# Mamba state-space block followed by top-2 mixture-of-experts feed-forward layer

A Trainium2 kernel in raw Bass, and a series of changes to it. Each change is traced through the code, then its result is given.

The kernel walks NT chunks of 512 tokens, each in NQ = CH * NF = 16 steps of NR = 4 slices. In a step ACT writes a decay into `psH[:, r, :]`, Pool writes the input term into `X`, DVE scans over time in place in `psH` and multiplies the state by `C4` back into `X`, and PE sums `X` into `psY`; `dA_ready`, `bx_ready`, `scan_done`, `hc_ready` and `y_acc` order them. After each step of an even chunk ACT copies the last column of each `psH` bank into `carry`, from which the next chunk's scans start. Projections, normalisation, routing and a shared feed-forward network are fitted between the steps by `PE_STEPS`, `ACT_STEPS` and `DVE_STEPS`, with `psP` as a two-bank ring counted by `p_full` and `p_free`, and SP moves rows through `xr`, `rep`, `ob` and DRAM. A later stage runs the routed rows through the experts block by block, and a last stage adds everything up, normalises and stores the output.

## The inputs

The reference program's inputs, by name, type and shape:

~~~text
L0_attn_x: float32 [4, 1024, 256]
L0_attn_norm_scale: float32 [256]
L0_attn_w_in: float32 [256, 1024]
L0_attn_conv_w: float32 [4, 1, 512]
L0_attn_conv_b: float32 [512]
L0_attn_A_log: float32 [512, 16]
L0_attn_D: float32 [512]
L0_attn_w_xproj: float32 [512, 48]
L0_attn_w_dt: float32 [16, 512]
L0_attn_b_dt: float32 [512]
L0_attn_w_out: float32 [512, 256]
L0_ffn_norm_weight: float32 [256]
L0_ffn_router_w: float32 [8, 256]
L0_ffn_sw1: float32 [256, 1024]
L0_ffn_sb1: float32 [1024]
L0_ffn_sw2: float32 [1024, 256]
L0_ffn_sb2: float32 [256]
L0_ffn_ew1: float32 [8, 256, 1024]
L0_ffn_eb1: float32 [8, 1024]
L0_ffn_ew2: float32 [8, 1024, 256]
L0_ffn_eb2: float32 [8, 256]
~~~

## The kernel

This version passes the check below. Parts that the changes do not touch are left out, as marked.

~~~python
from contextlib import ExitStack
import concourse.bass as bass
from concourse import mybir
ALU = mybir.AluOpType
ACT = mybir.ActivationFunctionType
F32 = mybir.dt.float32
I32 = mybir.dt.int32
U32 = mybir.dt.uint32
AX_X = mybir.AxisListType.X
ds = bass.ds
P = 128
TC = 512
NSUB = TC // P
class Chain:
    def __init__(self, eng, sem):
        self.eng, self.sem, self.before, self.n = eng, sem, 0, 0
    def start(self, before):
        self.before, self.n = before, 0
    def done(self, instruction):
        instruction.then_inc(self.sem, 1)
        self.n += 1
        return self
    def wait(self):
        self.eng.wait_ge(self.sem, self.before + self.n)
def build(nc, x, norm_scale, w_in, conv_w, conv_b, A_log, D_skip, w_xproj, w_dt, b_dt, w_out,
          norm_weight, router_w, sw1, sb1, sw2, sb2, ew1, eb1, ew2, eb2, out):
    NB, L, D = x.shape
    T = NB * L
    NT = T // TC
    HALVES = L // TC
    NSUBS = T // P
    DI = w_in.shape[1] // 2
    CH = DI // P
    N = A_log.shape[1]
    R = w_dt.shape[0]
    K = conv_w.shape[0]
    DC = D // P
    E, H = eb1.shape
    HC = H // P
    O = ew2.shape[2]
    TOPK = 2
    MC = 2 * CH
    NR = 4
    GJ = P // NR
    NF = N * GJ // P
    NG = N // NF
    NQ = CH * NF
    assert HALVES == 2 and D == O
    REGION = T + P
    NBLK = (TOPK * T + E * (P - 1)) // P
    SPARE = NBLK - TOPK * T // P
    ROWS = E * REGION + SPARE * P
    xt = x.rearrange("b l d -> (b l) d")
    ot = out.rearrange("b l d -> (b l) d")
    bc_dram = nc.dram_tensor("bc_dram", [2, 2 * N, TC], F32).ap()
    ud_dram = nc.dram_tensor("ud_dram", [2, CH, P, 2, TC], F32).ap()
    acc_dram = nc.dram_tensor("acc_dram", [T, O], F32).ap()
    ROW = D + 4
    rows_dram = nc.dram_tensor("rows_dram", [ROWS, ROW], F32).ap()
    CON = T + 2
    con_dram = nc.dram_tensor("con_dram", [TOPK * CON, O], F32).ap()
# ... lines 62 to 74 left out
    with ExitStack() as whole:
        def sem(name):
            return whole.enter_context(nc.semaphore(name))
        def alloc(ctx):
            return lambda name, shape, dt=F32: ctx.enter_context(nc.sbuf_tensor(name, shape, dt))
# ... lines 80 to 100 left out
        SE = NSUB * E
# ... lines 102 to 124 left out
        psH = whole.enter_context(nc.psum_tensor("psH", [P, NR, TC], F32))
        psA = whole.enter_context(nc.psum_tensor("psA", [P, 2, TC], F32))
        psP = whole.enter_context(nc.psum_tensor("psP", [P, 2, TC], F32))
        psY, psS = psA[:, 0, :], psA[:, 1, :]
        def vec(name, i=0):
            a = vec_at[name] + i
            return vecs[:, a:a + 1]
        half = E * HC * O // 2
        rep = big[:, 0:half].rearrange("p (a w r t) -> p a w r t", a=2, w=2, r=NR)
        NX = 4
        X = big[:, half:].rearrange("p (n r t) -> p n r t", n=NX, r=NR)
# ... lines 136 to 278 left out
        PE_STEPS = {0: ([("D", 2, 0)], [("D", 3, 0), ("N", 5, -2), ("U", 7, -2)]),
# ... lines 280 to 294 left out
        PE_FIRST = [("T", 0), ("T", 1), ("I", 0), ("I", 1), ("C", 0), ("I", 2), ("C", 1), ("I", 3), ("C", 2), ("C", 3),
                    ("X", 0), ("D", 0), ("D", 1)]
        LAST = ([("N", 5, NT - 2), ("O", 0, NT - 1), ("O", 1, NT - 1), ("U", 7, NT - 2), ("N", 6, NT - 2), ("N", 7, NT - 2)] +
                [(use, i, NT - 1) for use, i in [("R", 0), ("R", 1), ("L", 0), ("U", 0), ("U", 1), ("N", 0), ("P", 0)]] +
                [(use, i + d, NT - 1) for i in range(1, 7) for use, d in (("U", 1), ("N", 0))] + [("N", 7, NT - 1)])
        def pe_step(k, n):
            parts = tuple([(use, i, k + d) for use, i, d in part if 0 <= k + d < NT] for part in PE_STEPS[n])
            if k == 0 and n == 0:
                parts[1].extend([("I", CH, 0), ("I", CH + 1, 0)])
            if k == 0 and n == 1:
                parts = ([("I", CH + 2, 0)], [("I", CH + 3, 0)] + parts[0] + parts[1])
            if k >= NT:
                parts = ([], LAST if (k, n) == (NT, 0) else [])
            return parts
        ORDER = [(0, use) for use in PE_FIRST]
        for k in range(NT + 2):
            for n in range(NQ):
                for part in pe_step(k, n):
                    ORDER += [(t, (use, i)) for use, i, t in part if use != "N"]
        PLACE = {at: i for i, at in enumerate(ORDER)}
        USES = len(ORDER)
        assert len(PLACE) == USES
        def bank_of(k, use):
            return PLACE[k, use] % 2
        def pwait(eng, k, use):
            eng.wait_ge(p_full, PLACE[k, use] + 1)
            return psP[:, bank_of(k, use), :]
        def evacuated(eng, k, *uses):
            for use in uses:
                eng.wait_ge(p_free[bank_of(k, use)], PLACE[k, use] // 2 + 1)
        def products(Q, r):
            return Q * NR + r + 1
        def summed(Q):
            return Q + 1
        def settled(eng):
            eng.sem_inc(s_passed, 1)
        def after(eng, sem, count):
            if not isinstance(count, int) or count > 0:
                eng.wait_ge(sem, count)
        def stage1_over(eng):
            for i in range(2):
                eng.wait_ge(p_free[i], (USES + 1 - i) // 2)
        def stage3_over(eng):
            for i in range(2):
                eng.wait_ge(eo_out[i], 16 * ((NBLK + 1 - i) // 2))
        W1_DMAS = 4
        SETUP2 = 8
        PAIRS = HC // 2
        PER_HALF = PAIRS
        UPS = 2 * PAIRS
        SCATTERS = 16 * TOPK * NSUB
        @block.gpsimd
        def _(pool):
# ... lines 348 to 366 left out
            def input_chunk(k, c):
                g, j = k * CH + c, c % 2
                pool.wait_ge(sp_act, 6 * (g // 2) + 6)
                evacuated(pool, k, ("D", c))
                nc.gpsimd.tensor_tensor(spe[:, j], spe[:, j], ud[:, j, 0], ALU.subtract).then_inc(sp_pool, 1)
                nc.gpsimd.tensor_tensor(spr[:, j], spr[:, j], ud[:, j, 1], ALU.add).then_inc(sp_pool, 1)
                pool.wait_ge(sp_pool, 3 * g + 2)
                nc.gpsimd.tensor_tensor(ud[:, j, 0], spr[:, j], spe[:, j], ALU.add).then_inc(sp_pool, 1)
                pool.wait_ge(sp_pool, 3 * g + 3)
                pool.wait_ge(xs_ready, k + 1)
                nc.gpsimd.tensor_tensor(ud[:, j, 1], ud[:, j, 0], xs[:, k % 2, c], ALU.mult).then_inc(u_ready, 1)
            def input_step(k, q):
                c, f = q // NF, q % NF
# ... lines 380 to 384 left out
                if Q >= NX:
                    pool.wait_ge(y_acc, summed(Q - NX))
                nc.gpsimd.tensor_tensor(X[:, Q % NX], rep[:, g % 2, 1],
                                        B4[:, f:f + 1, :].broadcast_to([P, NR, TC]),
# ... lines 389 to 417 left out
            def place(k):
# ... lines 419 to 425 left out
                nc.gpsimd.tensor_copy(slots_now[:], pick[:, :, :, 0]).then_inc(rows_ready, 1)
            def scatter(k, part):
                pool.wait_ge(rows_ready, k + 1)
                pool.wait_ge(nrm_ready, 2 * k + 2)
# ... lines 430 to 435 left out
            SCATTER_AT = {4: 0, 5: 1, 6: 2, 8: 3}
# ... lines 437 to 443 left out
            nc.gpsimd.tensor_tensor(rstd1[:, NSUB:], rstd1[:, NSUB:], less_half[:, NSUB:],
                                    ALU.pow).then_inc(s_rstd, 1)
            pool.wait_ge(u_ready, 1)
            pool.sem_inc(sp_pool, 3)
            input_chunk(0, 1)
# ... lines 449 to 464 left out
            for k in (NT - 2, NT - 1):
# ... lines 466 to 468 left out
                if k == NT - 2:
                    pool.wait_ge(y_acc, NT * NQ)
                    nc.gpsimd.memset(zero[:], 0.0).then_inc(s_base, 1)
                    roots(NT - 1)
                    choose(NT - 1)
            def hand_out(i, par):
                pool.wait_ge(eo_ready, i + 1)
                settled(pool)
                nc.gpsimd.indirect_dma_start(
                    out=con_dram, out_offset=bass.IndirectOffsetOnAxis(ap=dest[:, par, :], axis=0),
                    in_=eo[:, par, :], in_offset=None).then_inc(eo_out[par], 16)
            def one_pass(t):
                for par in range(2):
                    hand_out(t * 2 + par, par)
# ... lines 483 to 490 left out
        def _(sp):
# ... lines 492 to 504 left out
            def store_bc(k):
                evacuated(sp, k, ("X", 0))
                sp.dma_start(bc_dram[k % 2], proj[R:R + 2 * N, :]).then_inc(bcw_done, 16)
            def load_b(k, f):
                sp.wait_ge(bcw_done, 16 * (k + 1))
                after(sp, bx_ready, (k - 1) * NQ + NQ - NF + f + 1)
                for i in range(NG):
                    row = i * NF + f
                    sp.dma_start(B4[i * GJ:(i + 1) * GJ, f, :],
                                 bc_dram[k % 2][row:row + 1, :].broadcast_to([GJ, TC])).then_inc(b_here[f], 16)
            def load_c(k, f):
                sp.wait_ge(bcw_done, 16 * (k + 1))
                if k:
                    sp.wait_ge(hc_ready, products(k * NQ - NF + f, NR - 1))
                for i in range(NG):
                    row = N + i * NF + f
                    sp.dma_start(C4[i * GJ:(i + 1) * GJ, f, :],
                                 bc_dram[k % 2][row:row + 1, :].broadcast_to([GJ, TC])).then_inc(c_here[f], 16)
            def store_ud(k, c):
                sp.wait_ge(u_ready, k * CH + c + 1)
                sp.dma_start(ud_dram[k % 2, c], ud[:, c % 2]).then_inc(ud_out[c % 2], 16)
            def load_rep(k, c):
                g = k * CH + c
                sp.wait_ge(ud_out[c % 2], 16 * (g // 2 + 1))
                after(sp, bx_ready, (g - 2) * NF + NF)
                after(sp, dA_ready, ((g - 2) * NF + NF) * NR)
                src = ud_dram[k % 2, c].rearrange("(r j) w t -> j w r t", j=GJ)
                for i in range(NG):
                    sp.dma_start(rep[i * GJ:(i + 1) * GJ, g % 2], src).then_inc(rep_here[g % 2], 16)
            def rows_of(k):
                return x_rows[:, k * NSUB:(k + 1) * NSUB, :]
            def load_xr(k):
                pwait(sp, k - 1, ("T", DC - 1))
                sp.dma_start(xr[:], rows_of(k)).then_inc(xr_here, 16)
            def load_x(k):
                if k >= 2:
                    sp.wait_ge(scattered, SCATTERS * (k - 1))
                    sp.wait_ge(acc_done, 4 * (k - 1))
                sp.dma_start(xrow[:, k % 2, :, 0:D], rows_of(k)).then_inc(x_here[k % 2], 16)
            def store_acc(k, h):
                sp.wait_ge(acc_done, 4 * k + 2 * h + 2)
                to = acc_dram[k * TC + h * 2 * P:k * TC + (h + 1) * 2 * P, :]
                sp.dma_start(to.rearrange("(s p) d -> p s d", p=P), ob[:]).then_inc(acc_out, 16)
            load_xr(1)
            store_bc(0)
            for f in range(NF):
                load_b(0, f)
            store_ud(0, 0)
            sp.wait_ge(s_bn, NSUBS - NSUB)
            load_rep(0, 0)
            load_c(0, 0)
            store_ud(0, 1)
            for f in range(1, NF):
                load_c(0, f)
            load_rep(0, 1)
            sp.dma_start(sw1_s[:], sw1.rearrange("(c p) n -> p c n", p=P)).then_inc(s_w2, 16)
            sp.dma_start(sw2_s[:], sw2.rearrange("(c p) n -> p c n", p=P)).then_inc(s_w2, 16)
            sp.dma_start(sb2_s[:], sb2.rearrange("(a n) -> a n", a=1)).then_inc(s_w2, 16)
            for k in range(NT):
                if k:
                    load_rep(k, 1)
                if k + 2 < NT:
                    load_xr(k + 2)
                store_ud(k, 2)
                if k >= 2:
                    store_acc(k - 2, 1)
                load_rep(k, 2)
                store_ud(k, 3)
                load_x(k)
                load_rep(k, 3)
                if k + 1 < NT:
                    store_bc(k + 1)
                    load_b(k + 1, 0)
                    store_ud(k + 1, 0)
                    load_rep(k + 1, 0)
                    load_b(k + 1, 1)
                    load_c(k + 1, 0)
                    store_ud(k + 1, 1)
                    load_b(k + 1, 2)
                    load_c(k + 1, 1)
                    load_b(k + 1, 3)
                    load_c(k + 1, 2)
                if k:
                    store_acc(k - 1, 0)
                if k + 1 < NT:
                    load_c(k + 1, 3)
            sp.wait_ge(y_acc, NT * NQ)
            for e in range(E):
                sp.dma_start(ew2_s[:, e], ew2[e].rearrange("(c p) n -> p c n", p=P)).then_inc(s_w3, 16)
            sp.dma_start(eb2_s[:], eb2.rearrange("(a e) n -> a e n", a=1).broadcast_to([P, E, O])).then_inc(s_eb2, 16)
            store_acc(NT - 2, 1)
            sp.wait_ge(s_base, 1)
            for i in range(SPARE):
# ... lines 598 to 600 left out
            up_rows = ew1.rearrange("e (c p) n -> p e c n", p=P)
            def load_up(i, par):
                e = sp.value_load(block_exp[0:1, ds(i, 1)], min_val=0, max_val=E - 1)
                after(sp, A_done, i * 2 - 2 if not isinstance(i, int) or i >= 2 else 0)
                sp.dma_start(ew1_s[:, par:par + 1], up_rows[:, ds(e, 1)]).then_inc(up_here[par], 16)
            for i in range(2):
                load_up(i, i)
            store_acc(NT - 1, 0)
            with sp.Fori(0, E) as e:
                row = sp.value_load(tail_row[0:1, ds(e, 1)], min_val=0, max_val=(E - 1) * REGION + T)
                sp.dma_start(rows_dram[ds(row, P), :], zero[:]).then_inc(zeroed, 16)
            sp.wait_ge(zeroed, 16 * (SPARE + E))
            sp.wait_ge(scattered, SCATTERS * NT)
            def load_block(i, par):
                row = sp.value_load(block_row[0:1, ds(i, 1)], min_val=0, max_val=ROWS - P)
                sp.dma_start(xb[:, par, :], rows_dram[ds(row, P), :]).then_inc(xb_here[par], 16)
            for i in range(2):
                load_block(i, i)
            store_acc(NT - 1, 1)
            for i in range(2):
                sp.wait_ge(T_done, i + 1)
                sp.wait_ge(meta_done, i + 1)
                load_block(i + 2, i)
                if i == 0:
                    load_up(2, 0)
            def one_pass(t):
                for par in range(2):
                    i = t * 2 + par
                    load_up(i + 3, 1 - par)
                    sp.wait_ge(T_done, i + 3)
                    sp.wait_ge(meta_done, i + 3)
                    load_block(i + 4, par)
            one_pass(0)
            sp.wait_ge(acc_out, 16 * 2 * NT)
            acc_rows = acc_dram.rearrange("(t p) d -> p t d", p=P)
            assert NBLK // 2 - 2 == NSUBS + 1
            with sp.Fori(1, NBLK // 2 - 2) as t:
                one_pass(t)
                sp.dma_start(xall[:, ds(t - 1, 1)], acc_rows[:, ds(t - 1, 1)]).then_inc(x_back, 16)
            load_up(NBLK - 2, 1)
            sp.wait_ge(T_done, NBLK - 2)
            sp.wait_ge(meta_done, NBLK - 2)
            load_block(NBLK - 1, 0)
            load_up(NBLK - 1, 0)
            stage3_over(sp)
            for k in range(NT):
                for j in range(TOPK):
                    rows = con_dram[2 + j * CON + k * TC:2 + j * CON + (k + 1) * TC, :]
                    sp.dma_start(con[:, k, j], rows.rearrange("(s p) d -> p s d", p=P)).then_inc(con_here[k], 16)
            for k in range(NT):
                sp.wait_ge(fin_ready, k + 1)
                sp.dma_start(ot.rearrange("(t p) d -> p t d", p=P)[:, k * NSUB:(k + 1) * NSUB, :],
                             xall[:, k * NSUB:(k + 1) * NSUB, :]).then_inc(out_done, 16)
            sp.wait_ge(out_done, 16 * NT)
        @block.scalar
        def _(act):
# ... lines 657 to 664 left out
            def read(k, use, out_, func, rows=P, **kw):
                src = pwait(act, k, use)[0:rows, :]
                nc.scalar.activation(out_, src, func, **kw).then_inc(p_free[bank_of(k, use)], 1)
# ... lines 668 to 675 left out
            def read_rows(k, d):
                read(k, ("T", d), xnT[:, d, :], ACT.Copy, scale=vec("norm_scale", d))
# ... lines 678 to 695 left out
            def read_conv(k, c):
                if c == 0 and k >= 2:
                    act.wait_ge(u_ready, (k - 1) * CH)
                    act.wait_ge(y_acc, (k - 1) * NQ)
                read(k, ("C", c), xs[:, k % 2, c, :], ACT.Identity, bias=vec("conv_b", c))
            def log_and_exp():
                act.preload_act_table_set("natural_log_exp_and_others")
            def silu_xs(k):
                evacuated(act, k, ("C", CH - 2), ("C", CH - 1))
                nc.scalar.activation(xs[:, k % 2], xs[:, k % 2], ACT.Silu).then_inc(xs_ready, 1)
                log_and_exp()
            def silu_gate(k):
                evacuated(act, k, ("I", MC - 2), ("I", MC - 1))
                nc.scalar.activation(res[:, k % 2], res[:, k % 2], ACT.Silu).then_inc(res_ready, 1)
                log_and_exp()
            def read_proj(k):
                if k:
                    act.wait_ge(bcw_done, 16 * k)
                read(k, ("X", 0), proj[:], ACT.Copy, rows=R + 2 * N)
            def dt_abs(k, c):
                g, j = k * CH + c, c % 2
                after(act, u_ready, g - 1)
                src = pwait(act, k, ("D", c))
                nc.scalar.activation(spe[:, j], src, ACT.Abs, bias=vec("b_dt", c)).then_inc(sp_act, 1)
            def dt_relu(k, c):
                read(k, ("D", c), spr[:, c % 2], ACT.Relu, bias=vec("b_dt", c))
            def dt_exp(k, h):
                act.wait_ge(sp_act, 6 * (2 * k + h) + 2)
                nc.scalar.activation(spe[:], spe[:], ACT.Exp, scale=-1.0).then_inc(sp_act, 1)
            def dt_ln(k, h):
                act.wait_ge(sp_act, 6 * (2 * k + h) + 3)
                for j in range(2):
                    after(act, ud_out[j], 16 * (2 * k + h))
                nc.scalar.activation(ud[:, :, 1], spe[:], ACT.Ln, bias=1.0).then_inc(sp_act, 1)
            def dt_one_plus(k, h):
                nc.scalar.activation(ud[:, :, 0], spe[:], ACT.Copy, bias=1.0).then_inc(sp_act, 1)
            def dt_less_one(k, h):
                act.wait_ge(sp_act, 6 * (2 * k + h) + 5)
                nc.scalar.activation(ud[:, :, 0], ud[:, :, 0], ACT.Copy, bias=-1.0).then_inc(sp_act, 1)
            def dt_in(k, c):
                dt_abs(k, c)
                dt_relu(k, c)
# ... lines 738 to 746 left out
            def read_nT(k, d):
                read(k, ("R", d), nT[:, d, :], ACT.Copy, scale=vec("norm_weight", d))
            def read_logits(k):
                src = pwait(act, k, ("L", 0))[:, 0:SE]
                nc.scalar.activation(pk[:, 0:SE], src, ACT.Exp, scale=-1.0).then_inc(p_free[bank_of(k, ("L", 0))], 1)
            def one_more(k):
                evacuated(act, k, ("L", 0))
                nc.scalar.activation(pk[:, 0:SE], pk[:, 0:SE], ACT.Copy, bias=1.0).then_inc(prob_ready, 1)
            def read_slots(k):
                src = pwait(act, k, ("P", 0))[:, 0:SE + E]
                nc.scalar.activation(pk[:, 2 * SE:], src, ACT.Copy).then_inc(p_free[bank_of(k, ("P", 0))], 1)
            def relu_up(k, i):
                src = pwait(act, k, ("U", i))
                after(act, o_done, k * UPS + i - 1)
                for m in range(2):
                    ins = nc.scalar.activation(hT2[:, i % 2, m, :], src[:, m * 2 * P:(m + 1) * 2 * P], ACT.Relu,
                                               bias=vec("sb1", (i % PER_HALF) * 2 + m))
                    if m == 0:
                        ins.then_inc(relu_done, 1)
                ins.then_inc(p_free[bank_of(k, ("U", i))], 1)
            ACT_STEPS = {(0, 2): [(dt_in, 0, 2)], (0, 3): [(relu_up, -2, 6)],
# ... lines 768 to 782 left out
                         (0, 1): [(read_slots, -2)], (14, 2): [(relu_up, -1, 4)],
                         (15, 0): [(norm_row, 2, 0)], (15, 1): [(norm_row, 2, 1)],
                         (15, 2): [(norm_row, 2, 2), (relu_up, -1, 5)], (15, 3): [(norm_row, 2, 3)]}
            GATES_0 = {(1, 1): [(read_in, 0, 4)], (1, 2): [(read_in, 0, 5)], (1, 3): [(read_in, 0, 6)],
                       (2, 0): [(read_in, 0, 7)]}
            def parts(k, at):
                for part, d, *which in (GATES_0.get(at, []) if k == 0 else []) + ACT_STEPS.get(at, []):
                    if 0 <= k + d < NT:
                        part(k + d, *which)
            def keep_state(Q, r):
                k, q = Q // NQ, Q % NQ
                if Q >= 0 and k % HALVES == 0:
                    last = psH[:, r, TC - 1:TC]
                    nc.scalar.activation(carry[:, q, r:r + 1], last, ACT.Copy).then_inc(carry_done, 1)
                    act.wait_ge(carry_done, (k // HALVES) * NQ * NR + q * NR + r + 1)
            def decay(k, q, r):
                c, f = q // NF, q % NF
                g, Q = k * CH + c, k * NQ + q
                if f == 0 and r == 0:
                    act.wait_ge(rep_here[g % 2], 64 * (g // 2 + 1))
                if Q:
                    act.wait_ge(hc_ready, products(Q - 1, r))
                keep_state(Q - 1, r)
                nc.scalar.activation(psH[:, r, :], rep[:, g % 2, 0, r, :], ACT.Exp,
                                     scale=A_q[:, c, r, f:f + 1]).then_inc(dA_ready, 1)
            for d in range(DC):
                read_rows(0, d)
            act.wait_ge(s_A, 16 * NG)
            nc.scalar.activation(A_q[:], A_q[:], ACT.Exp).then_inc(s_neg, 1)
            read_in(0, 0)
            read_in(0, 1)
            for c in range(CH):
                read_conv(0, c)
                if c + 2 < CH:
                    read_in(0, c + 2)
                evacuated(act, 0, ("C", c))
                nc.scalar.activation(xs[:, 0, c], xs[:, 0, c], ACT.Silu).then_inc(s_xs0 if c < CH - 1 else xs_ready, 1)
            log_and_exp()
            read_proj(0)
# ... lines 822 to 824 left out
            act.wait_ge(sp_act, 3)
            nc.scalar.activation(ud[:, 0, 1], spe[:, 0], ACT.Ln, bias=1.0).then_inc(s_first, 1)
            nc.scalar.activation(ud[:, 0, 0], spe[:, 0], ACT.Copy, bias=1.0).then_inc(s_first, 1)
            act.wait_ge(s_first, 2)
            nc.scalar.activation(ud[:, 0, 0], ud[:, 0, 0], ACT.Copy, bias=-1.0).then_inc(s_first, 1)
            nc.scalar.activation(ud[:, 1, 1], spe[:, 1], ACT.Ln, bias=1.0).then_inc(sp_act, 1)
            nc.scalar.activation(ud[:, 1, 0], spe[:, 1], ACT.Copy, bias=1.0).then_inc(sp_act, 1)
            act.wait_ge(sp_act, 5)
            nc.scalar.activation(ud[:, 1, 0], ud[:, 1, 0], ACT.Copy, bias=-1.0).then_inc(sp_act, 1)
            act.wait_ge(rwT_full, 1)
            nc.scalar.activation(rwT[:], psS[:, 0:DC * E].rearrange("p (c e) -> p c e", c=DC),
                                 ACT.Copy).then_inc(rwT_ready, 1)
            for s in range(NSUB):
                norm_row(1, s)
            act.wait_ge(s_neg, 2)
            for k in range(NT):
                for q in range(NQ):
                    for r in range(NR):
                        decay(k, q, r)
                        parts(k, (q, r))
            read_slots(NT - 2)
            relu_up(NT - 2, 6)
            relu_up(NT - 2, 7)
            normalize(NT - 1, 0)
            normalize(NT - 1, 1)
            read_nT(NT - 1, 0)
            read_nT(NT - 1, 1)
            read_logits(NT - 1)
            one_more(NT - 1)
            relu_up(NT - 1, 0)
            relu_up(NT - 1, 1)
            read_slots(NT - 1)
            for i in range(2, UPS):
                relu_up(NT - 1, i)
            def scale_rows(i, par):
                act.wait_ge(T_done, i + 1)
                for d in range(DC):
                    ins = nc.scalar.activation(nTb[:, par, d, :], psP[:, 0, d * P:(d + 1) * P], ACT.Copy,
                                               scale=vec("norm_weight", d))
                ins.then_inc(nTb_ready, 1)
            def relu(i, par):
                for a in range(2):
                    part = hT[:, par, a * (HC // 2):(a + 1) * (HC // 2), :]
                    act.wait_ge(hb_ready, i * 2 + (a + 1))
                    nc.scalar.activation(part, part, ACT.Relu).then_inc(hr_ready, 1)
            def weigh(i, par):
                act.wait_ge(eb_ready, i + 1)
                nc.scalar.activation(eo[:, par, :], eb[:, par, :], ACT.Copy, scale=wt[:, par, 2:3]).then_inc(eo_ready, 1)
# ... lines 873 to 875 left out
            def one_pass(t):
                for par in range(2):
                    relu(t * 2 + (par + 1), 1 - par)
                    scale_rows(t * 2 + (par + 2), par)
                    weigh(t * 2 + par, par)
# ... lines 881 to 889 left out
            def root4(k):
                act.wait_ge(v4_ready, k + 1)
                nc.scalar.activation(scf[:, k, 1, :], scf[:, k, 0, :], ACT.Sqrt).then_inc(sq4_ready, 1)
            def finish4(k):
                act.wait_ge(nb4_ready, k + 1)
                for s in range(NSUB):
                    row = xall[:, k * NSUB + s, :]
                    ins = nc.scalar.activation(row, row, ACT.Identity, scale=scf[:, k, 2, s:s + 1],
                                               bias=scf[:, k, 3, s:s + 1])
                ins.then_inc(fin_ready, 1)
# ... lines 900 to 905 left out
        def _(dve):
# ... lines 907 to 921 left out
            for t in range(NSUB, NSUBS):
                nc.vector.bn_stats(out=st1[:, t, :], in_=x0[:, t, :]).then_inc(s_bn, 1)
            dve.wait_ge(s_bn, NSUBS - NSUB)
            for t in range(NSUB, NSUBS):
                nc.vector.bn_aggr(out=mv1[:, t, :], in_=st1[:, t, :]).then_inc(s_bn, 1)
            later = rstd1[:, NSUB:]
            dve.wait_ge(s_bn, 2 * (NSUBS - NSUB))
            nc.vector.tensor_tensor(later, mv1[:, NSUB:, 0], mv1[:, NSUB:, 0], ALU.mult).then_inc(s_bn, 1)
            dve.wait_ge(s_bn, 2 * (NSUBS - NSUB) + 1)
            nc.vector.tensor_tensor(later, later, mv1[:, NSUB:, 1], ALU.add).then_inc(s_bn, 1)
            dve.wait_ge(s_bn, 2 * (NSUBS - NSUB) + 2)
            nc.vector.tensor_scalar(later, later, 1e-5, None, ALU.add).then_inc(s_ms, 1)
            dve.wait_ge(s_neg, 1)
            nc.vector.tensor_scalar(A_q[:], A_q[:], -1.0, None, ALU.mult).then_inc(s_neg, 1)
            dve.wait_ge(s_first, 3)
            nc.vector.tensor_tensor(spe[:, 0], spe[:, 0], ud[:, 0, 0], ALU.subtract).then_inc(s_u0, 1)
            nc.vector.tensor_tensor(spr[:, 0], spr[:, 0], ud[:, 0, 1], ALU.add).then_inc(s_u0, 1)
            dve.wait_ge(s_u0, 2)
            nc.vector.tensor_tensor(ud[:, 0, 0], spr[:, 0], spe[:, 0], ALU.add).then_inc(s_u0, 1)
            dve.wait_ge(s_u0, 3)
            dve.wait_ge(xs_ready, 1)
            nc.vector.tensor_tensor(ud[:, 0, 1], ud[:, 0, 0], xs[:, 0, 0], ALU.mult).then_inc(u_ready, 1)
            def scan(k, q, r):
                Q = k * NQ + q
                if r == 0:
                    dve.wait_ge(bx_ready, Q + 1)
                    if k % HALVES:
                        dve.wait_ge(carry_done, (k // HALVES) * NQ * NR + (q + 1) * NR)
                dve.wait_ge(dA_ready, Q * NR + r + 1)
                start = carry[:, q, r:r + 1] if k % HALVES else 0.0
                nc.vector.tensor_tensor_scan(psH[:, r, :], psH[:, r, :], X[:, Q % NX, r, :], start,
                                             ALU.mult, ALU.add).then_inc(scan_done, 1)
            def output_step(Q, r):
                f = Q % NF
                if Q % NQ < NF:
                    dve.wait_ge(c_here[f], 64 * (Q // NQ + 1))
                dve.wait_ge(scan_done, Q * NR + r + 1)
                nc.vector.tensor_tensor(X[:, Q % NX, r, :], psH[:, r, :], C4[:, f, :],
                                        ALU.mult).then_inc(hc_ready, 1)
            def gate(k, c):
                g = k * CH + c
                dve.wait_ge(y_acc, (g + 1) * NF)
                if c == 0:
                    dve.wait_ge(res_ready, k + 1)
                nc.vector.tensor_tensor(res[:, k % 2, c, :], psY, res[:, k % 2, c, :], ALU.mult).then_inc(z_done, 1)
            link = Chain(dve, d_link)
            def residual(k, j):
                src = pwait(dve, k, ("O", j)).rearrange("p (s d) -> p s d", s=2)
                if j == 0:
                    dve.wait_ge(x_here[k % 2], 16 * (k // 2 + 1))
                rows = xrow[:, k % 2, 2 * j:2 * j + 2, 0:D]
                ins = nc.vector.scalar_tensor_tensor(out=rows, in0=rows, scalar=2.0, in1=src, op0=ALU.mult, op1=ALU.add)
                ins.then_inc(p_free[bank_of(k, ("O", j))], 1)
            def stats(k, s):
                if s % 2 == 0:
                    evacuated(dve, k, ("O", s // 2))
                link.done(nc.vector.bn_stats(out=st6[:, s, :], in_=xrow[:, k % 2, s, 0:D]))
            def moments(k):
                link.wait()
                for s in range(NSUB):
                    ins = nc.vector.bn_aggr(out=mv[:, s, :], in_=st6[:, s, :])
                ins.then_inc(v_ready, 1)
            def prob_inverse(k):
                dve.wait_ge(prob_ready, k + 1)
                after(dve, rows_ready, k)
                link.done(nc.vector.reciprocal(prob, prob))
            def best_scores(k):
                link.wait()
                for s in range(NSUB):
                    link.done(nc.vector.max(out=best[:, s, :], in_=prob[:, s, :]))
            def best_experts(k):
                link.wait()
                for s in range(NSUB):
                    ins = nc.vector.max_index(out=best_no[:, s, :], in_max=best[:, s, :], in_values=prob[:, s, :])
                ins.then_inc(best_ready, 1)
            def add_rows(k, h, i):
                s = 2 * h + i
                dve.wait_ge(o_done, k * UPS + (h + 1) * PER_HALF)
                dve.wait_ge(n1_ready, k + 1)
                after(dve, acc_out, 16 * (2 * k + h))
                nc.vector.scalar_tensor_tensor(out=ob[:, i, :], in0=xrow[:, k % 2, s, 0:D], scalar=nbias[:, k % 2, 1, s:s + 1],
                                               in1=psS[:, i * O:(i + 1) * O], op0=ALU.mult,
                                               op1=ALU.add).then_inc(acc_done, 1)
            DVE_STEPS = {(0, 3): [(gate, -1, 3)], (4, 3): [(gate, 0, 0)], (8, 3): [(gate, 0, 1)], (12, 3): [(gate, 0, 2)],
                         (2, 2): [(residual, -1, 0)], (3, 0): [(residual, -1, 1)],
                         (3, 1): [(add_rows, -2, 1, 0)], (3, 2): [(add_rows, -2, 1, 1)],
                         (3, 3): [(stats, -1, 0), (stats, -1, 1)], (4, 0): [(stats, -1, 2)], (4, 1): [(stats, -1, 3)],
                         (4, 2): [(moments, -1)],
                         (11, 2): [(prob_inverse, -1)], (11, 3): [(best_scores, -1)], (12, 0): [(best_experts, -1)],
                         (14, 1): [(add_rows, -1, 0, 0)], (14, 2): [(add_rows, -1, 0, 1)]}
            def parts(k, at):
                for part, d, *which in DVE_STEPS.get(at, []):
                    if 0 <= k + d < NT:
                        part(k + d, *which)
            for k in range(NT):
                for q in range(NQ):
                    scan(k, q, 0)
                    if k or q:
                        output_step(k * NQ + q - 1, 3)
                    parts(k, (q, 0))
                    for r in range(1, NR):
                        scan(k, q, r)
                        output_step(k * NQ + q, r - 1)
                        parts(k, (q, r))
            output_step(NT * NQ - 1, 3)
            gate(NT - 1, CH - 1)
            for j in range(2):
                residual(NT - 1, j)
                stats(NT - 1, 2 * j)
                stats(NT - 1, 2 * j + 1)
            moments(NT - 1)
            for i in range(2):
                add_rows(NT - 2, 1, i)
            prob_inverse(NT - 1)
            best_scores(NT - 1)
            best_experts(NT - 1)
            dve.wait_ge(s_c2, SETUP2)
            evacuated(dve, NT - 1, ("P", 0))
            link.done(nc.vector.tensor_tensor(cum[:], base, region[:], ALU.subtract)).wait()
            link.done(nc.vector.tensor_scalar(nblk[:], cum[:], 1.0 / P, (P - 1) / (2.0 * P), ALU.mult, ALU.add)).wait()
            link.done(nc.vector.tensor_copy(nblk_i[:], nblk[:])).wait()
            link.done(nc.vector.tensor_copy(nblk[:], nblk_i[:])).wait()
            link.done(nc.vector.tensor_tensor_scan(cum[:], ones[:, 0:E], nblk[:], 0.0, ALU.mult, ALU.add)).wait()
            i_e = blk_no[:].unsqueeze(2).broadcast_to([1, NBLK, E])
            link.done(nc.vector.tensor_tensor(passed[:, 0], i_e, cum[0:1].unsqueeze(1).broadcast_to([1, NBLK, E]),
                                              ALU.is_ge)).wait()
            link.done(nc.vector.tensor_tensor(passed[:, 1], passed[:, 0],
                                              nblk[0:1].unsqueeze(1).broadcast_to([1, NBLK, E]), ALU.mult)).wait()
# ... lines 1050 to 1072 left out
            def hold_meta(i, par, turn):
                dve.wait_ge(xb_here[par], turn * 16 + 16)
                if not isinstance(i, int) or i >= 2:
                    dve.wait_ge(m_link, i * 2 - 2)
                nc.vector.tensor_copy(mt[:, par, :], xb[:, par, D:D + 4]).then_inc(meta_done, 1)
# ... lines 1078 to 1089 left out
            def add_b2(i, par, turn):
                e = dve.value_load(block_exp[0:1, ds(i, 1)], min_val=0, max_val=E - 1)
                dve.wait_ge(B_done, i + 1)
                nc.vector.tensor_tensor(eb[:, par, :], psP[:, 1, 0:O], eb2_s[:, e, :], ALU.add).then_inc(eb_ready, 1)
            hold_meta(0, 0, 0)
            add_b1(0, 0)
            def one_pass(t):
                for par in range(2):
                    add_b1(t * 2 + (par + 1), 1 - par)
                    hold_meta(t * 2 + (par + 1), 1 - par, t + par)
                    meta(t * 2 + par, par, t)
                    add_b2(t * 2 + par, par, t)
# ... lines 1102 to 1115 left out
            def moments4(k):
                rows = xall[:, k * NSUB:(k + 1) * NSUB, :]
                if k == 0:
                    dve.wait_ge(x_back, 16 * NSUBS)
                dve.wait_ge(both_ready, k + 1)
                link4.done(nc.vector.tensor_tensor(rows, rows, con[:, k, 0], ALU.add)).wait()
# ... lines 1122 to 1128 left out
            def scales(k):
                dve.wait_ge(sq4_ready, k + 1)
                link4.done(nc.vector.reciprocal(scf[:, k, 2, :], scf[:, k, 1, :])).wait()
                nc.vector.scalar_tensor_tensor(out=scf[:, k, 3, :], in0=mvf[:, k, :, 0], scalar=-1.0,
                                               in1=scf[:, k, 2, :], op0=ALU.mult, op1=ALU.mult).then_inc(nb4_ready, 1)
# ... lines 1134 to 1139 left out
        def _(pe):
# ... lines 1141 to 1144 left out
            def fill(k, use):
                i = bank_of(k, use)
                after(pe, p_free[i], PLACE[k, use] // 2)
                return psP[:, i, :]
            def transposes(k, d):
                pe.wait_ge(xr_ready, k + 1)
                dst = fill(k, ("T", d))
                for s in range(NSUB):
                    ins = nc.tensor.transpose(dst[:, s * P:(s + 1) * P], xr[:, s, d * P:(d + 1) * P], ident[:])
                ins.then_inc(p_full, 1)
# ... lines 1155 to 1174 left out
            def x_proj(k, _):
# ... lines 1176 to 1178 left out
                for c in range(CH):
                    if k == 0:
                        pe.wait_ge(*((s_xs0, c + 1) if c < CH - 1 else (xs_ready, 1)))
                    ins = nc.tensor.matmul(dst[0:R + 2 * N, :], w_xp_s[:, c, :], xs[:, k % 2, c, :],
                                           start=(c == 0), stop=(c == CH - 1))
                ins.then_inc(p_full, 1)
            def dt_proj(k, c):
                dst = fill(k, ("D", c))
                evacuated(pe, k, ("X", 0))
                nc.tensor.matmul(dst, w_dt_s[:, c * P:(c + 1) * P], proj[0:R, :],
                                 start=True, stop=True).then_inc(p_full, 1)
            def rows_up(k, d):
                dst = fill(k, ("R", d))
                pe.wait_ge(nrm_ready, 2 * k + 2)
                for s in range(NSUB):
                    ins = nc.tensor.transpose(dst[:, s * P:(s + 1) * P], xrow[:, k % 2, s, d * P:(d + 1) * P], ident[:])
                ins.then_inc(p_full, 1)
# ... lines 1196 to 1245 left out
            def skip(k, c):
                g = k * CH + c
                pe.wait_ge(xs_ready, k + 1)
                after(pe, z_done, g)
                nc.tensor.matmul(psY, skipd[:, c, :], xs[:, k % 2, c, :], start=True, stop=False,
                                 skip_group_check=True)
            def add_state(Q):
# ... lines 1253 to 1255 left out
                for r in range(NR):
                    pe.wait_ge(hc_ready, products(Q, r))
                    ins = nc.tensor.matmul(psY[r * GJ:(r + 1) * GJ, :], gsum[:], X[:, Q % NX, r, :],
                                           start=False, stop=(f == NF - 1), skip_group_check=True)
# ... lines 1260 to 1270 left out
            WORK = {"T": transposes, "I": in_proj, "C": conv, "X": x_proj, "D": dt_proj, "O": out_proj,
                    "R": rows_up, "L": router, "P": positions, "U": up, "N": down}
            def work(part):
                for use, i, t in part:
                    WORK[use](t, i)
# ... lines 1276 to 1282 left out
            for k in range(NT + 2):
                for n in range(NQ):
                    first, rest = pe_step(k, n)
                    Q = k * NQ + n
# ... lines 1287 to 1295 left out
            def rows_T(i, par, turn):
                pe.wait_ge(xb_here[par], turn * 16 + 16)
                after(pe, nTb_ready, i)
                for d in range(DC):
                    ins = nc.tensor.transpose(psP[:, 0, d * P:(d + 1) * P], xb[:, par, d * P:(d + 1) * P], ident[:])
                ins.then_inc(T_done, 1)
# ... lines 1302 to 1326 left out
            def one_pass(t):
                for par in range(2):
                    i = t * 2 + par
                    expert_up(i + 1, 1 - par, t + par)
                    rows_T(i + 2, par, t + 1)
                    expert_down(i, par)
# ... lines 1333 to 1341 left out
_INS = ['x', 'norm_scale', 'w_in', 'conv_w', 'conv_b', 'A_log', 'D', 'w_xproj', 'w_dt', 'b_dt', 'w_out']
_FFN = ['norm_weight', 'router_w', 'sw1', 'sb1', 'sw2', 'sb2', 'ew1', 'eb1', 'ew2', 'eb2']
def kernel(**inputs):
# ... lines 1345 to 1350 left out
    for name in ['L0_attn_' + n for n in _INS] + ['L0_ffn_' + n for n in _FFN]:
        a = _np.ascontiguousarray(inputs[name])
        arrays[f"in_{name}_dram"] = a
        args.append(nc.dram_tensor(f"in_{name}_dram", a.shape, _mybir.dt.from_np(a.dtype), kind="ExternalInput").ap())
    shape = inputs['L0_attn_x'].shape
    args.append(nc.dram_tensor("out_0_dram", shape, _mybir.dt.float32, kind="ExternalOutput").ap())
# ... lines 1357 to 1360 left out
~~~

## The check

Each version is built for the chip and then run in the instruction-level simulator with its race detector on. The run must end, and the outputs must be finite and agree with the reference within bounds. A version can fail by a data race (a PSUM bank conflict among them), a semaphore race, a deadlock, NaN or inf, wrong values, a read of memory that it has not written, or a refusal by the build. The simulator fills memory that was never written with NaN and refuses most reads of bytes that still belong to an earlier tile.

## Change 1, to the kernel above

~~~diff
--- before.py
+++ after.py
@@ -324,6 +324,15 @@
                 eng.wait_ge(p_free[bank_of(k, use)], PLACE[k, use] // 2 + 1)
         def products(Q, r):
             return Q * NR + r + 1
+        AHEAD = (3, 8)
+        def ahead(q, r):
+            return q in AHEAD and r >= 2
+        def decay_of(q, r):
+            if not ahead(q, r):
+                return psH[:, r, :]
+            if q == 8:
+                return spe[:, r - 2]
+            return xr[:, 2 * (r - 2):2 * (r - 1), :].rearrange("p s d -> p (s d)")
         def summed(Q):
             return Q + 1
         def settled(eng):
@@ -535,6 +544,8 @@
                 return x_rows[:, k * NSUB:(k + 1) * NSUB, :]
             def load_xr(k):
                 pwait(sp, k - 1, ("T", DC - 1))
+                if k >= 2:
+                    sp.wait_ge(scan_done, ((k - 2) * NQ + 3) * NR + NR)
                 sp.dma_start(xr[:], rows_of(k)).then_inc(xr_here, 16)
             def load_x(k):
                 if k >= 2:
@@ -563,12 +574,12 @@
             for k in range(NT):
                 if k:
                     load_rep(k, 1)
-                if k + 2 < NT:
-                    load_xr(k + 2)
                 store_ud(k, 2)
                 if k >= 2:
                     store_acc(k - 2, 1)
                 load_rep(k, 2)
+                if k + 2 < NT:
+                    load_xr(k + 2)
                 store_ud(k, 3)
                 load_x(k)
                 load_rep(k, 3)
@@ -792,6 +803,7 @@
             def keep_state(Q, r):
                 k, q = Q // NQ, Q % NQ
                 if Q >= 0 and k % HALVES == 0:
+                    act.wait_ge(scan_done, Q * NR + r + 1)
                     last = psH[:, r, TC - 1:TC]
                     nc.scalar.activation(carry[:, q, r:r + 1], last, ACT.Copy).then_inc(carry_done, 1)
                     act.wait_ge(carry_done, (k // HALVES) * NQ * NR + q * NR + r + 1)
@@ -800,10 +812,13 @@
                 g, Q = k * CH + c, k * NQ + q
                 if f == 0 and r == 0:
                     act.wait_ge(rep_here[g % 2], 64 * (g // 2 + 1))
-                if Q:
-                    act.wait_ge(hc_ready, products(Q - 1, r))
-                keep_state(Q - 1, r)
-                nc.scalar.activation(psH[:, r, :], rep[:, g % 2, 0, r, :], ACT.Exp,
+                if not ahead(q, r):
+                    if Q:
+                        act.wait_ge(hc_ready, products(Q - 1, r))
+                    keep_state(Q - 1, r)
+                elif q == 8 and r == 2:
+                    act.wait_ge(u_ready, (k + 1) * CH)
+                nc.scalar.activation(decay_of(q, r), rep[:, g % 2, 0, r, :], ACT.Exp,
                                      scale=A_q[:, c, r, f:f + 1]).then_inc(dA_ready, 1)
             for d in range(DC):
                 read_rows(0, d)
@@ -840,7 +855,13 @@
             for k in range(NT):
                 for q in range(NQ):
                     for r in range(NR):
-                        decay(k, q, r)
+                        if not ahead(q, r):
+                            decay(k, q, r)
+                        if q in AHEAD and r == 1:
+                            for later in range(2, NR):
+                                decay(k, q, later)
+                            for later in range(2, NR):
+                                keep_state(k * NQ + q - 1, later)
                         parts(k, (q, r))
             read_slots(NT - 2)
             relu_up(NT - 2, 6)
@@ -948,8 +969,10 @@
                     if k % HALVES:
                         dve.wait_ge(carry_done, (k // HALVES) * NQ * NR + (q + 1) * NR)
                 dve.wait_ge(dA_ready, Q * NR + r + 1)
+                if ahead(q, r) and k % HALVES == 0:
+                    dve.wait_ge(carry_done, (k // HALVES) * NQ * NR + (q - 1) * NR + r + 1)
                 start = carry[:, q, r:r + 1] if k % HALVES else 0.0
-                nc.vector.tensor_tensor_scan(psH[:, r, :], psH[:, r, :], X[:, Q % NX, r, :], start,
+                nc.vector.tensor_tensor_scan(psH[:, r, :], decay_of(q, r), X[:, Q % NX, r, :], start,
                                              ALU.mult, ALU.add).then_inc(scan_done, 1)
             def output_step(Q, r):
                 f = Q % NF
~~~

ACT writes the r >= 2 decays of q = 3 and 8 early, into `xr` and `spe`; `load_xr` moves and waits on `scan_done`, and `keep_state` waits on `scan_done` itself. Two things are to be checked: whether ACT's `keep_state` read of a `psH` bank is kept apart from DVE's accesses to it, and whether `xr` and `spe` are free from each early decay until its scan.

`psH` is `[P, NR, TC]` in float32, so each `psH[:, r, :]` is 512 * 4 = 2048 bytes, one bank. After a scan two engines read it: DVE in `output_step` and ACT in `keep_state`. At k = 0, q = 3, ACT calls `keep_state(k * NQ + q - 1, later)` with Q = 2, r = 2 and waits on `scan_done` for 2 * 4 + 2 + 1 = 11. DVE's `output_step(2, 2)` waits for the same 11. ACT's last wait on the products, in `decay(0, 3, 1)`, is `hc_ready` at `products(2, 1)` = 10; `output_step(2, 2)` makes it 11. One event releases both reads, and neither waits for the other.

For `xr`, `load_xr(k + 2)` waits for `scan_done` at (16 * k + 3) * 4 + 4, the last scan of q = 3. For `spe`, ACT waits on `u_ready` for `(k + 1) * CH`, past Pool's use of it.

Those guards say nothing about `psH`. The Trainium skill ("PSUM — Partial Sum Buffer") counts two engines reading one bank and quadrant together as a collision, so these reads race.

Verdict: it fails with a data race.

Result: the version failed with a data race.

~~~text
PsumBankConflict: PSUM bank conflict (core 0): Activation READ(psH) and the earlier DVE READ(psH) both use PSUM bank 2, partitions 0-31, and nothing orders them: the earlier instruction is DVE instruction #114 and engine Activation is only synchronized with DVE instructions through #112. Two engines may not access one 2048-byte PSUM bank within the same 32-partition quadrant at the same time, reads included and whether or not their bytes overlap (here partitions 0-127 on DVE and 0-127 on Activation): the bank is one single-ported RAM per partition and the hardware does not arbitrate. On trn2 the NEFF runs to completion and NRT reports TRAINIUM_NC_ERROR_TYPE_PSUM_COLLISION (NRT_EXEC_COMPLETED_WITH_ERR, code 1004), a colliding read can return corrupted data and a colliding Activation or DVE write is mostly dropped; measured for every pairing of a PE write, an Activation read or write and a DVE read or write in one block, clean across quadrants and across banks. Order the two with a semaphore wait, or put them on different banks. (neuron-cc's scheduler fences such pairs, in a pass concourse does not run; Tile serializes the accesses to each PSUM bank.)
[cut]
~~~

## Change 2, to the kernel above

~~~diff
--- before.py
+++ after.py
@@ -1010,9 +1010,15 @@
                          (11, 2): [(prob_inverse, -1)], (11, 3): [(best_scores, -1)], (12, 0): [(best_experts, -1)],
                          (14, 1): [(add_rows, -1, 0, 0)], (14, 2): [(add_rows, -1, 0, 1)]}
             def parts(k, at):
+                late = []
                 for part, d, *which in DVE_STEPS.get(at, []):
-                    if 0 <= k + d < NT:
+                    if not 0 <= k + d < NT:
+                        continue
+                    if k == NT and part is add_rows and d == -1:
+                        late.append((part, k + d, *which))
+                    else:
                         part(k + d, *which)
+                return late
             for k in range(NT):
                 for q in range(NQ):
                     scan(k, q, 0)
@@ -1024,17 +1030,10 @@
                         output_step(k * NQ + q, r - 1)
                         parts(k, (q, r))
             output_step(NT * NQ - 1, 3)
-            gate(NT - 1, CH - 1)
-            for j in range(2):
-                residual(NT - 1, j)
-                stats(NT - 1, 2 * j)
-                stats(NT - 1, 2 * j + 1)
-            moments(NT - 1)
-            for i in range(2):
-                add_rows(NT - 2, 1, i)
-            prob_inverse(NT - 1)
-            best_scores(NT - 1)
-            best_experts(NT - 1)
+            late = []
+            for q in range(NQ):
+                for r in range(NR):
+                    late += parts(NT, (q, r))
             dve.wait_ge(s_c2, SETUP2)
             evacuated(dve, NT - 1, ("P", 0))
             link.done(nc.vector.tensor_tensor(cum[:], base, region[:], ALU.subtract)).wait()
~~~

DVE's written-out tail after the last scan is replaced by running `DVE_STEPS` once more at k = NT, with the `add_rows` calls of NT - 1 collected in `late`. Two things are to be checked: whether `add_rows(NT - 2, 1, i)` can get its `o_done` count before `moments(NT - 1)` has run, and whether each `add_rows` of NT - 1 still runs exactly once.

At k = NT the table yields `gate(NT - 1, 3)`, `residual` 0 at (2, 2) and 1 at (3, 0), `add_rows(NT - 2, 1, i)` at (3, 1) and (3, 2), and `moments(NT - 1)` at (4, 2). `add_rows` needs `o_done` up to `("N", 7, NT - 2)`. In `LAST` that entry precedes `("R", 0)`, the first to wait for `nrm_ready` of NT - 1. Ahead of it, `("U", 7, NT - 2)` reuses the bank of `("O", 0, NT - 1)`, which `residual(NT - 1, 0)` has freed. ACT issues `relu_up(NT - 2, 6)` and `relu_up(NT - 2, 7)` before `normalize(NT - 1, 0)`. `n1_ready` at NT - 1 was already required by `add_rows(NT - 2, 0, 0)`. The count therefore arrives without `moments(NT - 1)`.

`late` takes the two `add_rows` with d = -1 and no line of the diff calls them. The printed calls give `acc_done` 4 * NT - 4, the same in both versions, while `store_acc(NT - 1, 1)` needs 4 * NT. The four calls for NT - 1 thus belong to lines the diff leaves alone, and each runs once.

Verdict: it passes the check.

Result: the version passed the check.

## Change 3, to the kernel above

This one passes the check and is taken as given; a later change starts from it.

~~~diff
--- before.py
+++ after.py
@@ -324,6 +324,15 @@
                 eng.wait_ge(p_free[bank_of(k, use)], PLACE[k, use] // 2 + 1)
         def products(Q, r):
             return Q * NR + r + 1
+        AHEAD = (3, 8)
+        def ahead(q, r):
+            return q in AHEAD and r >= 2
+        def decay_of(q, r):
+            if not ahead(q, r):
+                return psH[:, r, :]
+            if q == 8:
+                return spe[:, r - 2]
+            return xr[:, 2 * (r - 2):2 * (r - 1), :].rearrange("p s d -> p (s d)")
         def summed(Q):
             return Q + 1
         def settled(eng):
@@ -535,6 +544,8 @@
                 return x_rows[:, k * NSUB:(k + 1) * NSUB, :]
             def load_xr(k):
                 pwait(sp, k - 1, ("T", DC - 1))
+                if k >= 2:
+                    sp.wait_ge(scan_done, ((k - 2) * NQ + 3) * NR + NR)
                 sp.dma_start(xr[:], rows_of(k)).then_inc(xr_here, 16)
             def load_x(k):
                 if k >= 2:
@@ -563,12 +574,12 @@
             for k in range(NT):
                 if k:
                     load_rep(k, 1)
-                if k + 2 < NT:
-                    load_xr(k + 2)
                 store_ud(k, 2)
                 if k >= 2:
                     store_acc(k - 2, 1)
                 load_rep(k, 2)
+                if k + 2 < NT:
+                    load_xr(k + 2)
                 store_ud(k, 3)
                 load_x(k)
                 load_rep(k, 3)
@@ -792,6 +803,7 @@
             def keep_state(Q, r):
                 k, q = Q // NQ, Q % NQ
                 if Q >= 0 and k % HALVES == 0:
+                    act.wait_ge(hc_ready, products(Q, r))
                     last = psH[:, r, TC - 1:TC]
                     nc.scalar.activation(carry[:, q, r:r + 1], last, ACT.Copy).then_inc(carry_done, 1)
                     act.wait_ge(carry_done, (k // HALVES) * NQ * NR + q * NR + r + 1)
@@ -800,10 +812,13 @@
                 g, Q = k * CH + c, k * NQ + q
                 if f == 0 and r == 0:
                     act.wait_ge(rep_here[g % 2], 64 * (g // 2 + 1))
-                if Q:
-                    act.wait_ge(hc_ready, products(Q - 1, r))
-                keep_state(Q - 1, r)
-                nc.scalar.activation(psH[:, r, :], rep[:, g % 2, 0, r, :], ACT.Exp,
+                if not ahead(q, r):
+                    if Q:
+                        act.wait_ge(hc_ready, products(Q - 1, r))
+                    keep_state(Q - 1, r)
+                elif q == 8 and r == 2:
+                    act.wait_ge(u_ready, (k + 1) * CH)
+                nc.scalar.activation(decay_of(q, r), rep[:, g % 2, 0, r, :], ACT.Exp,
                                      scale=A_q[:, c, r, f:f + 1]).then_inc(dA_ready, 1)
             for d in range(DC):
                 read_rows(0, d)
@@ -840,7 +855,13 @@
             for k in range(NT):
                 for q in range(NQ):
                     for r in range(NR):
-                        decay(k, q, r)
+                        if not ahead(q, r):
+                            decay(k, q, r)
+                        if q in AHEAD and r == 1:
+                            for later in range(2, NR):
+                                decay(k, q, later)
+                            for later in range(2, NR):
+                                keep_state(k * NQ + q - 1, later)
                         parts(k, (q, r))
             read_slots(NT - 2)
             relu_up(NT - 2, 6)
@@ -948,8 +969,10 @@
                     if k % HALVES:
                         dve.wait_ge(carry_done, (k // HALVES) * NQ * NR + (q + 1) * NR)
                 dve.wait_ge(dA_ready, Q * NR + r + 1)
+                if ahead(q, r) and k % HALVES == 0:
+                    dve.wait_ge(carry_done, (k // HALVES) * NQ * NR + (q - 1) * NR + r + 1)
                 start = carry[:, q, r:r + 1] if k % HALVES else 0.0
-                nc.vector.tensor_tensor_scan(psH[:, r, :], psH[:, r, :], X[:, Q % NX, r, :], start,
+                nc.vector.tensor_tensor_scan(psH[:, r, :], decay_of(q, r), X[:, Q % NX, r, :], start,
                                              ALU.mult, ALU.add).then_inc(scan_done, 1)
             def output_step(Q, r):
                 f = Q % NF
~~~

## Change 4, on top of change 3

This one passes the check and is taken as given; later changes start from it.

~~~diff
--- before.py
+++ after.py
@@ -803,7 +803,6 @@
             def keep_state(Q, r):
                 k, q = Q // NQ, Q % NQ
                 if Q >= 0 and k % HALVES == 0:
-                    act.wait_ge(hc_ready, products(Q, r))
                     last = psH[:, r, TC - 1:TC]
                     nc.scalar.activation(carry[:, q, r:r + 1], last, ACT.Copy).then_inc(carry_done, 1)
                     act.wait_ge(carry_done, (k // HALVES) * NQ * NR + q * NR + r + 1)
@@ -860,9 +859,12 @@
                         if q in AHEAD and r == 1:
                             for later in range(2, NR):
                                 decay(k, q, later)
-                            for later in range(2, NR):
-                                keep_state(k * NQ + q - 1, later)
+                            act.wait_ge(hc_ready, products(k * NQ + q - 1, 2))
+                            keep_state(k * NQ + q - 1, 2)
                         parts(k, (q, r))
+                        if q in AHEAD and r == 1:
+                            act.wait_ge(hc_ready, products(k * NQ + q - 1, 3))
+                            keep_state(k * NQ + q - 1, 3)
             read_slots(NT - 2)
             relu_up(NT - 2, 6)
             relu_up(NT - 2, 7)
~~~

## Change 5, on top of change 4

~~~diff
--- before.py
+++ after.py
@@ -544,8 +544,6 @@
                 return x_rows[:, k * NSUB:(k + 1) * NSUB, :]
             def load_xr(k):
                 pwait(sp, k - 1, ("T", DC - 1))
-                if k >= 2:
-                    sp.wait_ge(scan_done, ((k - 2) * NQ + 3) * NR + NR)
                 sp.dma_start(xr[:], rows_of(k)).then_inc(xr_here, 16)
             def load_x(k):
                 if k >= 2:
@@ -574,6 +572,8 @@
             for k in range(NT):
                 if k:
                     load_rep(k, 1)
+                if k + 2 < NT:
+                    load_xr(k + 2)
                 store_ud(k, 2)
                 if k >= 2:
                     store_acc(k - 2, 1)
@@ -803,6 +803,7 @@
             def keep_state(Q, r):
                 k, q = Q // NQ, Q % NQ
                 if Q >= 0 and k % HALVES == 0:
+                    act.wait_ge(hc_ready, products(Q, r))
                     last = psH[:, r, TC - 1:TC]
                     nc.scalar.activation(carry[:, q, r:r + 1], last, ACT.Copy).then_inc(carry_done, 1)
                     act.wait_ge(carry_done, (k // HALVES) * NQ * NR + q * NR + r + 1)
@@ -859,11 +860,9 @@
                         if q in AHEAD and r == 1:
                             for later in range(2, NR):
                                 decay(k, q, later)
-                            act.wait_ge(hc_ready, products(k * NQ + q - 1, 2))
                             keep_state(k * NQ + q - 1, 2)
                         parts(k, (q, r))
                         if q in AHEAD and r == 1:
-                            act.wait_ge(hc_ready, products(k * NQ + q - 1, 3))
                             keep_state(k * NQ + q - 1, 3)
             read_slots(NT - 2)
             relu_up(NT - 2, 6)
~~~

The `hc_ready` wait returns to `keep_state`, `load_xr` loses its `scan_done` wait, and a `load_xr(k + 2)` call is added before `store_ud(k, 2)`, the call after `load_rep(k, 2)` remaining. Two things are to be checked: whether `xr_here` counts the loads as its waiters expect, and whether no load of `xr` overlaps the decays held there until their scans have read them.

Each `load_xr` call adds 16 to `xr_here`. `load_xr(1)` gives 16, and at k = 0 `load_xr(2)` is now called twice, before `store_ud(k, 2)` and after `load_rep(k, 2)`, giving 48 where one load per chunk gives 32. A count of 32 is reached with the second copy still to come.

At k = 0, q = 3, r = 1, ACT writes the decays of r = 2 and 3 over both halves of `xr`. For q = 3 the `ahead` branch of `decay` waits for nothing. The first `load_xr(2)` waits only for PE's `("T", DC - 1)` of chunk 1, and ACT takes up chunk 2 only in `(norm_row, 2, 0)` at (15, 0). No semaphore orders this DMA's write of `xr` against ACT's write, so either may land last.

The second call is also at fault. `load_rep(0, 2)` waits for `dA_ready` at 16, so the decays are written, but nothing waits for their scans to read them. The earlier call meets the decay's own write first, and that is the race.

Verdict: it fails with a data race.

Result: the version failed with a data race.

~~~text
RaceCondition: Single-core race (core 0)
WRITE(xr) without proper synchronization with prior op WRITE(xr) that updates xr_here to 32, but this WRITE only waited on xr_here >= 16. The prior op is SDMA packets on HWDGE queue of SP (qSPDynamicHW) engines 0,1,2,3,4,5,6,7,8,9,10,11,12,13,14,15 (#66 on engine 0).
Prior Instruction I-1402 :  SP DMACopy wait:S[p_full]>=21 out=[dt.float32@xr_set:[[1024, 128], [256, 4], [1, 256]]] in=[dt.float32@in_L0_attn_x_dram_set+262144:[[256, 128], [32768, 4], [1, 256]]] queue=qSPDynamicHW mode=Copy oob_is_err=True cce_op=AluOpType.bypass single_packet=False ant_dge_precooked=True  update:S[xr_here]+=16
[cut]
~~~
